# A change to a kernel

A Trainium2 kernel in Tile. Each change is traced through the code before it is run; then its result is given, and at the end why.

## The inputs

From the reference program:

~~~python
kernel_name = 'mk_flamingo_gated_d2_seqx_r4_3807a4'
~~~

The reference program's inputs, by name, type and shape:

~~~text
x: float32 [16, 256, 256]
ctx_1024: float32 [16, 256, 256]
g_xattn: float32 [2]
g_ffn: float32 [2]
L0_xattn_Wq: float32 [256, 256]
L0_xattn_bq: float32 [256]
L0_xattn_Wk: float32 [256, 256]
L0_xattn_bk: float32 [256]
L0_xattn_Wv: float32 [256, 256]
L0_xattn_bv: float32 [256]
L0_xattn_Wo: float32 [256, 256]
L0_xattn_bo: float32 [256]
L0_ffn_gate_w: float32 [8, 256]
L0_ffn_w1: float32 [8, 256, 896]
L0_ffn_w2: float32 [8, 896, 256]
L0_ffn_w3: float32 [8, 256, 896]
L1_xattn_Wq: float32 [256, 256]
L1_xattn_bq: float32 [256]
L1_xattn_Wk: float32 [256, 256]
L1_xattn_bk: float32 [256]
L1_xattn_Wv: float32 [256, 256]
L1_xattn_bv: float32 [256]
L1_xattn_Wo: float32 [256, 256]
L1_xattn_bo: float32 [256]
L1_ffn_router_weight: float32 [16, 256]
L1_ffn_e_bias: float32 [16]
L1_ffn_gate_w: float32 [16, 128, 256]
L1_ffn_up_w: float32 [16, 128, 256]
L1_ffn_down_w: float32 [16, 256, 128]
L1_ffn_sh_gate_w: float32 [256, 256]
L1_ffn_sh_up_w: float32 [256, 256]
L1_ffn_sh_down_w: float32 [256, 256]
~~~

## The kernel

This version passes the check below. Parts that the changes do not touch are left out, as marked.

~~~python
import math
from contextlib import ExitStack
import concourse.bass as bass
import concourse.tile as tile
from concourse import mybir
from concourse.masks import make_identity
from concourse._compat import with_exitstack
F32 = mybir.dt.float32
F16 = mybir.dt.float16
BF16 = mybir.dt.bfloat16
I32 = mybir.dt.int32
U32 = mybir.dt.uint32
AF = mybir.ActivationFunctionType
ALU = mybir.AluOpType
AX = mybir.AxisListType
PSUM = bass.MemoryType.PSUM
DRAM = bass.MemoryType.DRAM
P = 128
B, S, D = 16, 256, 256
NH, DH = 16, 16
NT = B * S // P
E0, F0, CAP = 8, 896, 80
FC = F0 // P
CR = 256
# ... lines 25 to 28 left out
PG = 256
GB = (8, 8)
NPA = tuple(4 * g + 16 for g in GB)
NPG = sum(NPA)
SEGE = (1, 3, 5, 7, 9, 11, 13, 14, 15)
WS = 64.0
EPS = 1e-5
TCK = dict(schedule_with_timeline_sim=True)
HP = 300
PB = (2, 1, 2, 2, 1)
EX, EX2 = 3, 2
WA, WB, WE = 0.5, 1.0, 0.5
SEG = 2
NB = 3
NV = 3
NX = 7
M0 = 9
MQ = 33
SH0 = 27
SHQ = 2
PL = (1, 1)
LA = 3
NX16 = 4
PX = 4
F1 = (4, 4, 5, 5, 6, 6, 7, 7, 8, 12, 13, 13, 14, 14, 15, 15, 16, 16, 17, 18)
PGQ = 12
W0 = 19
class Net:
    def __init__(self, ctx, tc, t):
        self.ctx, self.tc, self.nc, self.t = ctx, tc, tc.nc, t
        nc = self.nc
        self.cp = ctx.enter_context(tc.tile_pool(name="cp", bufs=1))
        self.dp = ctx.enter_context(tc.tile_pool(name="dp", bufs=1, space=DRAM))
        cp = self.cp
        self.ident = cp.tile([P, P], F32, tag="ident", name="ident")
        make_identity(nc, self.ident)
        self.identh = cp.tile([P, P], F16, tag="identh", name="identh")
        nc.vector.tensor_copy(self.identh, self.ident)
        self.negh = cp.tile([P, 8], F32, tag="negh", name="negh")
        nc.vector.memset(self.negh, -0.5)
        graw = cp.tile([P, 4], F32, tag="graw", name="graw")
        nc.sync.dma_start(graw, t["g"])
        self.tg = cp.tile([P, 4], F32, tag="tg", name="tg")
        nc.scalar.activation(self.tg, graw, AF.Tanh)
        self.tgw = cp.tile([P, 4], F32, tag="tgw", name="tgw")
        nc.vector.tensor_scalar(self.tgw, self.tg, 1.0 / WS, None, ALU.mult)
        self.x1q, self.scq = [], []
        self.X, self.crs, self.env, self.st, self.cnt = {}, {}, {}, {}, {}
        self.sx = None
    def tl(self, tag, shape, dt, name, bufs=1, sxb=1):
        n = self.cnt[tag] = self.cnt.get(tag, -1) + 1
        if self.sx is not None and n % 2:
            return self.sx.tile(shape, dt, tag=tag, name=name, bufs=sxb)
        return (self.pp if tag == "PT" else self.sp).tile(shape, dt, tag=tag, name=name, bufs=bufs)
    def dma(self, out, in_):
        return self.nc.sync.dma_start(out, in_)
    def rowsof(self, ap, b):
        return ap[b * S : b * S + S].rearrange("(t p) d -> p t d", p=P)
    def load_x(self, b, src):
        x = self.xp.tile([P, 2, D], F32, tag="X", name=f"X_{b}_{src.name if hasattr(src, 'name') else id(src)}")
        self.dma(x, src if len(src.shape) == 3 else self.rowsof(src, b))
        self.X[b] = x
    def fill(self, dst, r0, r1, c=1280):
        for r in range(r0, r1, c):
            n = min(c, r1 - r) // P
            self.dma(dst[r : r + n * P].rearrange("(c p) d -> p c d", p=P), self.zf.unsqueeze(1).broadcast_to([P, n, 2 * D]))
    def setup_moe(self):
        nc, cp, t = self.nc, self.cp, self.t
        self.tri = cp.tile([P, 2, P], BF16, tag="tri", name="tri")
        nc.vector.memset(self.tri, 1.0)
        nc.gpsimd.affine_select(self.tri[:, 0, :], self.tri[:, 0, :], pattern=[[1, P]], compare_op=ALU.is_ge, fill=0.0, base=0, channel_multiplier=-1)
        self.io8 = cp.tile([P, E0], F32, tag="io8", name="io8")
        nc.gpsimd.iota(self.io8, pattern=[[1, E0]], base=0, channel_multiplier=0, allow_small_or_imprecise_dtypes=True)
        g0 = cp.tile([P, 2, E0], F32, tag="g0", name="g0")
        nc.sync.dma_start(g0, t["gateT"].rearrange("(c p) e -> p c e", p=P))
        self.gT0 = cp.tile([P, 2, 2, E0], F16, tag="gT0", name="gT0")
        nc.scalar.activation(self.gT0[:, 0], g0, AF.Copy, scale=WS)
        nc.vector.scalar_tensor_tensor(self.gT0[:, 1], g0, WS, self.gT0[:, 0], ALU.mult, ALU.subtract)
        self.zb = cp.tile([P, B, 2, 2], F32, tag="zb", name="zb")
        nc.gpsimd.iota(self.zb.rearrange("p b i k -> p (b i k)"), pattern=[[P, 4 * B]], base=0, channel_multiplier=1, allow_small_or_imprecise_dtypes=True)
        self.rows = cp.tile([P, B, 2, 2], I32, tag="rows", name="rows")
        self.rowg = cp.tile([P, B, 2, 2], I32, tag="rowg", name="rowg")
        self.cw = cp.tile([P, B, 2, 2], F32, tag="cw", name="cw")
        self.XS0 = self.dp.tile([T0 + E0 * B * CAP, 2 * D], F16, tag="XS0", name="XS0")
        self.YD = self.dp.tile([P + E0 * B * CAP, D], F32, tag="YD", name="YD")
        self.WD = [[self.dp.tile([P, 6, D], F16, tag=f"WD{e}_{f}", name=f"WD{e}_{f}") for f in range(FC)] for e in range(E0)]
        self.dma(self.YD[:P], self.zf.bitcast(F32))
    def setup_moe1(self):
        nc, cp, t = self.nc, self.cp, self.t
        V = nc.vector
        rr = cp.tile([P, 2, E1], F32, tag="rr", name="rr")
        nc.sync.dma_start(rr, t["rwT"].rearrange("(c p) e -> p c e", p=P))
        self.rT = cp.tile([P, 2, 2, E1], F16, tag="rT", name="rT")
        nc.scalar.activation(self.rT[:, 0], rr, AF.Copy, scale=WS)
        V.scalar_tensor_tensor(self.rT[:, 1], rr, WS, self.rT[:, 0], ALU.mult, ALU.subtract)
        self.eb = cp.tile([P, E1], F32, tag="eb", name="eb")
        nc.sync.dma_start(self.eb, t["ebias"])
        self.io16 = cp.tile([P, E1], F32, tag="io16", name="io16")
        nc.gpsimd.iota(self.io16, pattern=[[1, E1]], base=0, channel_multiplier=0, allow_small_or_imprecise_dtypes=True)
        self.pidx = cp.tile([P, 1], F32, tag="pidx", name="pidx")
        nc.gpsimd.iota(self.pidx, pattern=[[1, 1]], base=0, channel_multiplier=1, allow_small_or_imprecise_dtypes=True)
        self.gtie = cp.tile([P, 2, NG, NG], F32, tag="gtie", name="gtie")
        V.memset(self.gtie, 1.0)
        nc.gpsimd.affine_select(self.gtie[:, 0], self.gtie[:, 0], pattern=[[1, NG], [-1, NG]], compare_op=ALU.is_ge, fill=0.0, base=-1, channel_multiplier=0)
        nc.gpsimd.affine_select(self.gtie[:, 1], self.gtie[:, 1], pattern=[[-1, NG], [1, NG]], compare_op=ALU.is_ge, fill=0.0, base=-1, channel_multiplier=0)
        self.cw1 = cp.tile([P, NT, K1], F32, tag="cw1", name="cw1")
        self.rows1 = cp.tile([P, NT, K1], I32, tag="rows1", name="rows1")
        self.pst = cp.tile([P, 4, E1], F32, tag="pst", name="pst")
        V.memset(self.pst, 0.0)
        self.XN1 = self.dp.tile([NT * P, 2 * D], F16, tag="XN1", name="XN1")
        self.XS1 = self.dp.tile([NPG * PG, 2 * D], F16, tag="XS1", name="XS1")
        self.Y1 = self.dp.tile([NPG * PG, D], F32, tag="Y1", name="Y1")
        self.WD1 = self.dp.tile([E1, P, 3, 2, D], F16, tag="WD1", name="WD1")
        self.pid, self.todo = {}, []
    def setup_dram(self):
        dp = self.dp
        self.DR1 = [dp.tile([2, 3, D, S], F16, tag=f"DR1_{b}", name=f"DR1_{b}") for b in range(B)]
        self.VD1, self.X1D, self.X2D, self.X3D = ([dp.tile([P, 2, D], F32, tag=f"{n}_{b}", name=f"{n}_{b}") for b in range(B)] for n in ("VD1", "X1D", "X2D", "X3D"))
        self.zf = self.cp.tile([P, 2 * D], F16, tag="zf", name="zf")
        self.nc.vector.memset(self.zf, 0.0)
    def ln(self, x, nm, n=2):
        nc, sp = self.nc, self.sp
        st = sp.tile([P, n, 6], F32, tag="lnst", name=f"lnst_{nm}")
        mv = sp.tile([P, n, 2], F32, tag="lnmv", name=f"lnmv_{nm}")
        for i in range(n):
            nc.vector.bn_stats(st[:, i, :], x[:, i, :])
            nc.vector.bn_aggr(mv[:, i, :], st[:, i, :])
        ve = sp.tile([P, n], F32, tag="lnve", name=f"lnve_{nm}")
        nc.vector.tensor_scalar(ve, mv[:, :, 1], EPS, None, ALU.add)
        rs = sp.tile([P, n], F32, tag="lnrs", name=f"lnrs_{nm}")
        nc.gpsimd.tensor_tensor(rs, ve, self.negh[:, :n], ALU.pow)
        xn = sp.tile([P, n, D], F32, tag="lnxn", name=f"lnxn_{nm}")
        for i in range(n):
            nc.vector.tensor_scalar(xn[:, i, :], x[:, i, :], mv[:, i, 0:1], rs[:, i : i + 1], ALU.subtract, ALU.mult)
        return xn
    def split16(self, src, tag, nm, bufs=1):
        nc = self.nc
        s16 = self.tl(tag, [P, 2, 2, D], F16, f"{tag}_{nm}", bufs)
        nc.scalar.activation(s16[:, :, 0, :], src, AF.Copy)
        nc.gpsimd.tensor_tensor(s16[:, :, 1, :], src, s16[:, :, 0, :], ALU.subtract)
        return s16
    def to_t(self, s16, tag, nm, bufs=1):
        dst = self.tl(tag, [P, 4, S], F16, f"{tag}_{nm}", bufs)
        for i in range(2):
            self.nc.sync.dma_start_transpose(dst[:, :, i * P : i * P + P], s16[:, i].rearrange("p h d -> p (h d)"))
        return dst
    def logits(self, pl, xT, w):
        for i in range(2):
            k = 0
            for cc in range(2):
                for a, x in ((0, 0), (1, 0), (0, 1)):
                    self.nc.tensor.matmul(pl[:, i, :], xT[:, 2 * a + cc, i * P : i * P + P], w[:, x, cc, :], start=k == 0, stop=k == 5)
                    k += 1
    def route0(self, b):
        nc, sp, psp = self.nc, self.sp, self.psM
        V = nc.vector
        nm = f"r0_{b}"
        x16 = self.split16(self.ln(self.X.pop(b), nm), "x16", nm, NX16)
        yield
        xT = self.to_t(x16, "xT", nm)
        yield
        pl = psp.tile([P, 2, E0], F32, tag="psm", name=f"pl_{nm}")
        self.logits(pl, xT, self.gT0)
        mx = sp.tile([P, 2], F32, tag="rmx", name=f"mx_{nm}")
        V.tensor_reduce(mx, pl, AX.X, ALU.max)
        pe = sp.tile([P, 2, E0], F32, tag="rpe", name=f"pe_{nm}")
        V.tensor_tensor(pe, pl, mx.unsqueeze(2).broadcast_to([P, 2, E0]), ALU.subtract)
        nc.scalar.activation(pe, pe, AF.Exp, scale=1.0 / WS)
        sm = sp.tile([P, 2], F32, tag="rsm", name=f"sm_{nm}")
# ... lines 198 to 200 left out
        v8 = sp.tile([P, 2, 8], F32, tag="rv8", name=f"v8_{nm}")
        i8 = sp.tile([P, 2, 8], U32, tag="ri8", name=f"i8_{nm}")
# ... lines 203 to 205 left out
        ix = sp.tile([P, 2, 2], F32, tag="rix", name=f"ix_{nm}")
        V.tensor_copy(ix, i8[:, :, :2])
        mk = sp.tile([P, 2, 2, E0], F32, tag="rmk", name=f"mk_{nm}")
        for i in range(2):
            V.tensor_tensor(mk[:, i], self.io8.unsqueeze(1).broadcast_to([P, 2, E0]), ix[:, i, :].unsqueeze(2).broadcast_to([P, 2, E0]), ALU.is_equal)
        mb = sp.tile([P, 2, E0], BF16, tag="rmb", name=f"mb_{nm}")
        V.tensor_tensor(mb, mk[:, :, 0, :], mk[:, :, 1, :], ALU.add)
        yield
        pc = psp.tile([P, 2, E0], F32, tag="psm", name=f"pc_{nm}")
# ... lines 215 to 217 left out
        cnt = sp.tile([P, 2, E0], F32, tag="rcn", name=f"cnt_{nm}")
        V.tensor_copy(cnt, pc)
        kp = sp.tile([P, 2, E0], F32, tag="rkp", name=f"kp_{nm}")
        V.scalar_tensor_tensor(kp, cnt, float(CAP), mb, ALU.is_le, ALU.mult)
        V.tensor_tensor(kp, kp, cnt, ALU.mult)
        pk = sp.tile([P, 2, 2], F32, tag="rpk", name=f"pk_{nm}")
# ... lines 224 to 226 left out
        kk = sp.tile([P, 2, 2], F32, tag="rkk", name=f"kk_{nm}")
# ... lines 228 to 232 left out
        if thr < CAP:
            V.tensor_scalar(pk, pk, float(thr), float((E0 - 1) * CR), ALU.is_gt, ALU.mult)
            V.tensor_tensor(ix, ix, pk, ALU.add)
        V.scalar_tensor_tensor(ix, ix, float(T0 + b * CAP + c0 * (E0 - 1) * CR - 1), self.zb[:, b], ALU.add, ALU.subtract)
        V.tensor_tensor(ix, ix, kk, ALU.mult)
        V.tensor_tensor(ix, ix, self.zb[:, b], ALU.add)
# ... lines 239 to 241 left out
        for i in range(2):
            for k in range(2):
                self.scq.append((self.XS0, self.rows[:, b, i, k : k + 1], x16[:, i], "scatter0"))
    def drain(self, n):
        for i in range(n):
            if self.scq:
                self.scatter(*self.scq.pop(0))
            yield
    def scatter(self, dst, idx, src, group):
        inst = self.nc.gpsimd.indirect_dma_start(out=dst, out_offset=bass.IndirectOffsetOnAxis(ap=idx, axis=0), in_=src.rearrange("p h d -> p (h d)"), in_offset=None)
        self.tc.declare_no_dep(inst.ins, group=group, reason="scatters write distinct rows")
        self.tc.add_to_no_dep_group(group, inst.ins)
        self.tc.declare_no_dep(inst.ins, group=group.replace("scatter", "load"), reason="blocks are loaded once all of their rows are written")
    def combine0(self, b):
        nc = self.nc
        self.load_x(b, self.X1D[b])
        x = self.X[b]
        n = P + E0 * CR * (((b + 1) * CAP - 1) // CR + 1)
        yield
        for i in range(2):
            for k in range(2):
                g = self.sp.tile([P, D], F32, tag="cg", name=f"cg_{b}_{i}_{k}", bufs=3)
                nc.gpsimd.indirect_dma_start(out=g, out_offset=None, in_=self.YD[:n], in_offset=bass.IndirectOffsetOnAxis(ap=self.rowg[:, b, i, k : k + 1], axis=0))
                nc.vector.scalar_tensor_tensor(x[:, i], g, self.cw[:, b, i, k : k + 1], x[:, i], ALU.mult, ALU.add)
                yield
    def glu(self, pu, hT, sl, silu=False):
        nc = self.nc
        if silu:
            nc.scalar.activation(sl, pu[:, 0], AF.Silu, scale=1.0 / WS)
            nc.vector.scalar_tensor_tensor(sl, pu[:, 1], 1.0 / WS, sl, ALU.mult, ALU.mult)
        else:
            nc.scalar.activation(sl, pu[:, 0], AF.Tanh, scale=0.5 / WS)
            nc.vector.scalar_tensor_tensor(sl, sl, 1.0, pu[:, 0], ALU.add, ALU.mult)
            nc.vector.scalar_tensor_tensor(sl, sl, 0.5 / WS / WS, pu[:, 1], ALU.mult, ALU.mult)
        nc.scalar.activation(hT[:, 0], sl, AF.Copy)
        nc.gpsimd.tensor_tensor(hT[:, 1], sl, hT[:, 0], ALU.subtract)
    def moe0(self):
        nc, tc, t = self.nc, self.tc, self.t
        V = nc.vector
        with ExitStack() as c:
            sp = c.enter_context(tc.tile_pool(name="m0", bufs=2, side="right", reuse_waits="tile"))
            seq = [(ch, e, f) for ch in range(NC0) for e in range(E0) for f in range(FC)]
            raws, w13, w2, xg = {}, {}, {}, {}
            def load_raw(n):
                if n < E0 * FC:
                    ch, e, f = seq[n]
                    r = sp.tile([P, 3, D], F32, tag="raw", name=f"raw_{n}")
                    for i, k in enumerate(("w1", "w3")):
                        self.dma(r[:, i].rearrange("p (c j) -> p c j", j=P), t[k][e, :, f * P : f * P + P].rearrange("(c p) j -> p c j", p=P))
                    self.dma(r[:, 2], t["w2"][e, f * P : f * P + P, :])
                    raws[n] = r
            def load_w(n):
# ... lines 294 to 296 left out
                a = w13[n] = sp.tile([P, 2, 2, D], F16, tag="w13", name=f"w13_{n}", bufs=LA + 2)
                b = w2[n] = sp.tile([P, 2, D], F16, tag="w2", name=f"w2_{n}", bufs=FC + LA + 2)
# ... lines 299 to 304 left out
                nc.scalar.activation(a[:, 0], r[:, :2], AF.Copy, scale=WS)
                V.scalar_tensor_tensor(a[:, 1], r[:, :2], WS, a[:, 0], ALU.mult, ALU.subtract)
                nc.scalar.activation(b[:, 0], r[:, 2], AF.Copy, scale=WS)
                V.scalar_tensor_tensor(b[:, 1], r[:, 2], WS, b[:, 0], ALU.mult, ALU.subtract)
                self.dma(wd[:, :4], a.rearrange("p a n d -> p (a n) d"))
                self.dma(wd[:, 4:], b)
            def load_x(n):
                if n < len(seq) and seq[n][2] == 0:
                    ch, e, f = seq[n]
                    x = xg[ch, e] = sp.tile([P, 4, CR], F16, tag="xg", name=f"xg_{ch}_{e}")
                    r0 = T0 + (ch * E0 + e) * CR
                    i = nc.sync.dma_start_transpose(x, self.XS0[r0 : r0 + CR])
                    tc.add_to_no_dep_group("load0", i.ins)
            def up(n, hT):
                ch, e, f = seq[n]
                w, x = w13.pop(n), xg[ch, e]
                pu = self.psU.tile([P, 2, CR], F32, tag="pu", name=f"pu0_{n}")
                for i in range(2):
                    k = 0
                    for cc in range(2):
                        for a, h in ((0, 0), (0, 1), (1, 0)):
                            nc.tensor.matmul(pu[:, i], w[:, a, i, cc * P : cc * P + P], x[:, 2 * h + cc], start=k == 0, stop=k == 5)
                            k += 1
                sl = sp.tile([P, CR], F32, tag="sl", name=f"sl0_{n}")
                self.glu(pu, hT[:, :, f], sl)
            def down(n0, hT):
                ch, e, f = seq[n0]
                py = self.psY.tile([P, 2, D], F32, tag="pu", name=f"py0_{n0}")
                m = 0
                for j in range(2):
                    k = 0
                    for f in range(FC):
                        for a, h in ((0, 0), (0, 1), (1, 0)):
                            nc.tensor.matmul(py[:, j], hT[:, a, f, j * P : j * P + P], w2[n0 + f][:, h, :], start=k == 0, stop=k == 3 * FC - 1)
                            k += 1
                            m += 1
                            if m % 6 == 0 and m < 6 * FC:
                                yield
                for f in range(FC):
                    w2.pop(n0 + f)
                ys = sp.tile([P, 2, D], F32, tag="ys", name=f"ys0_{n0}")
                nc.scalar.activation(ys, py, AF.Copy, scale=1.0 / WS)
                r0 = P + (ch * E0 + e) * CR
                self.dma(self.YD[r0 : r0 + CR].rearrange("(c p) d -> p c d", p=P), ys)
                yield
# ... lines 350 to 356 left out
            for n in range(len(seq) + FC):
                load_raw(n + LA + 2)
                load_w(n + LA)
                if n % FC == 0:
                    load_x(n + FC)
                    hp = hT if n else None
                    if n < len(seq):
                        hT = sp.tile([P, 2, FC, CR], F16, tag="hT", name=f"hT0_{n}")
                    dn = down(n - FC, hp) if n else None
                if n < len(seq):
                    up(n, hT)
                yield
                if dn:
                    next(dn)
                yield
    def route1(self, b):
        nc, sp = self.nc, self.sp
        nm = f"r1_{b}"
        x = self.X.pop(b)
        self.dma(self.X2D[b], x)
        x16 = self.split16(self.ln(x, nm), "x16", nm, NX16)
        self.dma(self.XN1[b * S : b * S + S].rearrange("(t p) d -> p t d", p=P), x16.rearrange("p t h d -> p t (h d)"))
        yield
        xT = self.to_t(x16, "xT", nm)
        yield
        pl = self.psM.tile([P, 2, E1], F32, tag="psm", name=f"pl_{nm}")
        self.logits(pl, xT, self.rT)
        if not self.x1q:
            self.sc1 = sp.tile([P, 2 * SEG, E1], F32, tag="gsc", name=f"sc_{nm}")
        nc.scalar.activation(self.sc1[:, 2 * len(self.x1q) : 2 * len(self.x1q) + 2], pl, AF.Exp, scale=-1.0 / WS)
        self.x1q.append(x16)
        yield
        if b in SEGE:
            q, self.x1q = self.x1q, []
            yield from self.place1(sp, self.psM, 2 * (b + 1) - 2 * len(q), q)
    def place1(self, sp, psp, t0, q):
        nc = self.nc
        V = nc.vector
        n = 2 * len(q)
        nm = f"g1_{t0}"
        def tl(shape, tag, dt=F32):
            return sp.tile(shape, dt, tag=f"g{tag}", name=f"{tag}_{nm}", bufs=1)
        sc = self.sc1[:, :n]
        V.tensor_scalar(sc, sc, 1.0, None, ALU.add)
        V.reciprocal(sc, sc)
        sb = tl([P, n, E1], "sb")
        V.tensor_tensor(sb, sc, self.eb.unsqueeze(1).broadcast_to([P, n, E1]), ALU.add)
        s4 = sb.rearrange("p t (g c) -> p t g c", c=4)
        a = tl([P, 6, n, NG], "a")
        s2 = sb.rearrange("p t (g h c) -> p (t g) h c", h=2, c=2)
        ap = a.rearrange("p k t g -> p k (t g)")
        for h in range(2):
            V.tensor_tensor(ap[:, 2 * h], s2[:, :, h, 0], s2[:, :, h, 1], ALU.max)
            V.tensor_tensor(ap[:, 2 * h + 1], s2[:, :, h, 0], s2[:, :, h, 1], ALU.min)
        V.tensor_tensor(ap[:, 4], ap[:, 0], ap[:, 2], ALU.max)
        V.tensor_tensor(ap[:, 5], ap[:, 0], ap[:, 2], ALU.min)
        V.tensor_tensor(ap[:, 1], ap[:, 1], ap[:, 3], ALU.max)
        V.tensor_tensor(ap[:, 5], ap[:, 5], ap[:, 1], ALU.max)
        V.tensor_tensor(ap[:, 4], ap[:, 4], ap[:, 5], ALU.add)
        gs = a[:, 4]
        yield
        c = tl([P, 2, n, NG * NG], "c")
        gj = gs.unsqueeze(2).broadcast_to([P, n, NG, NG])
        gi = gs.unsqueeze(3).broadcast_to([P, n, NG, NG])
# ... lines 421 to 425 left out
        V.tensor_scalar(a[:, 1], a[:, 0], 2.0, None, ALU.is_lt)
        ms = tl([P, n, E1], "ms")
        V.tensor_tensor(ms.rearrange("p t (g c) -> p t g c", c=4), s4, a[:, 1].unsqueeze(3).broadcast_to([P, n, NG, 4]), ALU.mult)
        V.tensor_scalar(ms, ms, 0.0, None, ALU.add)
        yield
        v8 = tl([P, n, 8], "v8")
        i8 = tl([P, n, 8], "i8", U32)
        for i in range(n):
            V.max(v8[:, i], ms[:, i])
            V.max_index(i8[:, i], v8[:, i], ms[:, i])
        ix = tl([P, n, K1], "ix")
        V.tensor_copy(ix, i8[:, :, :K1])
        em = tl([P, n, K1, E1], "em")
# ... lines 439 to 445 left out
        pc = psp.tile([P, n + 1, E1], F32, tag="psm", name=f"pc_{nm}")
# ... lines 447 to 465 left out
        need, npn, lo, hi, base, d, u, z = (st[:, i] for i in range(8))
# ... lines 467 to 499 left out
    def make_proj(self, L, idx, tp, after=None):
        nc, t, wp, sp = self.nc, self.t, self.wp, self.sp
        whl = wp.tile([P, 2, len(idx), 2, D], F16, tag=f"whl{L}", name=f"whl{L}")
        raws = {}
        for i in idx:
            raws[i] = tp.tile([P, 2, D], F32, tag=f"wraw{L}{i}", name=f"wraw{L}_{i}")
# ... lines 506 to 508 left out
        bqkv = wp.tile([P, 3, 2], F32, tag=f"bqkv{L}", name=f"bqkv{L}")
# ... lines 510 to 514 left out
        bo = tp.tile([1, D], F32, tag=f"bo{L}", name=f"bo{L}")
        self.dma(bo, t[f"bo{L}"])
        bob = wp.tile([64, D + P], F16, tag=f"bob{L}", name=f"bob{L}")
# ... lines 518 to 520 left out
        pb = self.psM.tile([P, 512], F32, tag="psm", name=f"pb{L}")
# ... lines 522 to 528 left out
    def proj(self, L, ps, wi, xh, xl):
        w = self.env[L][0][wi]
        for oc in range(2):
            n = 0
            for kc in range(2):
                for a, x in ((0, xh), (0, xl), (1, xh)):
                    self.nc.tensor.matmul(ps[:, oc, :], w[:, a, kc, oc * P : oc * P + P], x[:, kc, :], start=n == 0, stop=n == 5)
                    n += 1
            yield
    def split_qk(self, L, ps, wi, dr, nm):
        nc, sp = self.nc, self.sp
        bqkv = self.env[L][1]
        qb = sp.tile([P, 2, S], F32, tag="qb", name=f"qb_{nm}")
# ... lines 542 to 549 left out
        h = sp.tile([P, 2, 2, S], F16, tag="st2", name=f"st2_{nm}")
# ... lines 551 to 555 left out
    def load_ctx(self, b):
        if b < B and b not in self.crs:
            self.crs[b] = self.xp.tile([P, 2, S], F32, tag="cr", name=f"cr_{b}", bufs=2)
            self.dma(self.crs[b], self.t["ctxT"].rearrange("(c p) s -> p c s", p=P)[:, :, b * S : b * S + S])
    def ctx_split(self, b):
        nc = self.nc
        self.load_ctx(b)
        self.load_ctx(b + 1)
        cr = self.crs.pop(b)
        ch = self.sp.tile([P, 2, S], F16, tag="ch", name=f"ch_{b}")
        cl = self.sp.tile([P, 2, S], F16, tag="cl", name=f"cl_{b}")
        nc.scalar.activation(ch, cr, AF.Copy)
        nc.gpsimd.tensor_tensor(cl, cr, ch, ALU.subtract)
        return ch, cl
    def kv(self, L, b, c, dr, VZ):
# ... lines 571 to 573 left out
        pk = self.psM.tile([P, 2, S], F32, tag="psm", name=f"pk{L}_{b}")
        yield from self.proj(L, pk, 1, ch, cl)
        self.split_qk(L, pk, 1, dr, f"k{L}_{b}")
        pv = self.psM.tile([P, 2, S], F32, tag="psm", name=f"pv{L}_{b}")
# ... lines 578 to 591 left out
    def kv1(self, b):
        yield from self.kv(1, b, self.cst.pop(b), self.DR1[b], None)
    def attn_setup(self):
        nc, tc, t = self.nc, self.tc, self.t
        self.setup_dram()
        self.wp = wp = self.ctx2.enter_context(tc.tile_pool(name="wp", bufs=1))
        self.xp = self.ctx2.enter_context(tc.tile_pool(name="xp", bufs=NX))
        self.sp = self.ctx2.enter_context(tc.tile_pool(name="sp", bufs=2))
        self.pp = self.qx.enter_context(tc.tile_pool(name="pp", bufs=4))
        self.dq = self.ctx2.enter_context(tc.tile_pool(name="dq", bufs=3, space=DRAM))
        self.psT = self.px.enter_context(tc.tile_pool(name="psT", bufs=PB[0], space=PSUM))
        self.psA = self.px.enter_context(tc.tile_pool(name="psA", bufs=PB[1], space=PSUM))
        self.psM = self.px.enter_context(tc.tile_pool(name="psM", bufs=PB[2], space=PSUM))
        with tc.tile_pool(name="tp", bufs=1, side="right", reuse_waits="tile") as tp:
            self.load_x(0, t["x"])
            self.make_proj(0, (1, 0, 2, 3), tp, lambda i: self.load_ctx(0))
            self.rope = wp.tile([P, 3, S], F32, tag="rope", name="rope")
# ... lines 609 to 614 left out
            self.mk = mk = wp.tile([P, 2, P], F32, tag="mk", name="mk")
# ... lines 616 to 619 left out
            self.nmk = nmk = wp.tile([P, 3, P], F32, tag="nmk", name="nmk")
# ... lines 621 to 624 left out
            for i in range(NV):
                vz = self.pp.tile([P, 2, NH, 32], F32, bufs=1, tag=f"vz{i}", name=f"vz_{i}")
# ... lines 627 to 631 left out
            one = tp.tile([2, 8, S], F16, tag="one", name="one")
            nc.gpsimd.memset(one, 1.0)
            for i in range(NB):
                qk = self.pp.tile([113, 2, 8, S], F16, bufs=1, tag=f"qk{i}", name=f"qk_{i}")
# ... lines 636 to 638 left out
    def stage_a(self, L, b, fill):
        nc, sp = self.nc, self.sp
        it = L * B + b
        QK, VZ = self.QKb[it % NB], self.VZb[it % NV]
        dr = self.DR1[b] if L else self.dq.tile([2, 3, D, S], F16, tag="dr", name=f"dr_{b}")
# ... lines 644 to 652 left out
        xT = self.to_t(self.split16(self.ln(self.X[b], f"a{L}_{b}"), "a16", f"{L}_{b}"), "aT", f"{L}_{b}")
# ... lines 654 to 658 left out
        pq = self.psM.tile([P, 2, S], F32, tag="psm", name=f"pq{L}_{b}")
# ... lines 660 to 666 left out
    def stage_b(self, L, b):
        nc, tc, sp = self.nc, self.tc, self.sp
        QK, VZ = self.st[L * B + b]
        def score(hp, hf, qc, n):
            return QK[64 * hf : 64 * hf + 48, 0, hp, qc * P : qc * P + P], QK[64 * hf : 64 * hf + 48, 1, hp, :n]
        for gr in range(2):
            nm = sp.tile([P, 2, 2, 4], F32, tag="nm", name=f"nm{L}_{b}_{gr}")
            for qc in range(2):
                n = P if L == 1 and qc == 0 else S
                nh = 2 * S // n
                for h2 in range(4 // nh):
                    ss = [self.psE.tile([P, nh, n], F32, tag="pss", name=f"s{L}_{b}_{gr}_{qc}_{h2}_{hf}") for hf in range(2)]
# ... lines 679 to 682 left out
                    for hf in range(2):
# ... lines 684 to 686 left out
                        jk = sp.tile([P, S], BF16, tag="jk", name=f"jk{L}_{b}_{gr}_{qc}_{h2}_{hf}")
# ... lines 688 to 694 left out
            m16 = sp.tile([P, 2, 8], F16, tag="m16", name=f"m16{L}_{b}_{gr}")
            nc.vector.tensor_scalar(m16, nm.rearrange("p c f h -> p c (f h)"), -1.0 if L else 1.0, None, ALU.mult)
            pm = self.psM.tile([8, 2, P], F16, tag="psm", name=f"pm{L}_{b}_{gr}")
            for qc in range(2):
                nc.tensor.transpose(pm[:, qc, :], m16[:, qc], self.identh)
            mt = sp.tile([8, S], F16, tag="mt", name=f"mt{L}_{b}_{gr}")
# ... lines 701 to 705 left out
    def stage_c(self, L, b):
        nc, sp = self.nc, self.sp
        QK, VZ = self.st[L * B + b]
        def score(g, j, kc, q0):
            r0 = 64 * (j // 2)
            return QK[r0 : r0 + 49, 1, 2 * g + j % 2, kc * P : kc * P + P], QK[r0 : r0 + 49, 0, 2 * g + j % 2, q0:]
        OT = [None, None]
        PTs = {}
        av = [None]
        def avm(g):
            if g % 2 == 0:
                av[0] = self.psA.tile([P, 2, S], F32, tag="psa", name=f"av{L}_{b}_{g}")
            a = av[0]
            for kc in range(2):
                q0 = P if L == 1 and kc == 1 else 0
                for j in range(4):
                    nc.tensor.matmul(a[32 * j : 32 * j + 32, g % 2, q0:], VZ[:, kc, 8 * (j // 2) + 2 * g + j % 2, :], PTs[g, kc][:, j, q0:], start=kc == 0, stop=kc == 1)
                yield
            if g % 2 == 1:
                o = OT[g // 2] = self.tl("OT", [P, 2, S], F32, f"OT{L}_{b}_{g}", 3)
                nc.scalar.activation(o, a, AF.Copy)
        for g in range(4):
            for kc in range(2):
                PT = PTs[g, kc] = self.tl("PT", [P, 4, S], F32, f"PT{L}_{b}_{g}_{kc}", 4, PX)
                q0 = kc * P if L else 0
                nh = 2
                ss = [self.psT.tile([P, nh, S - q0], F32, tag="pss", name=f"t{L}_{b}_{g}_{kc}_{i}") for i in range(4 // nh)]
# ... lines 733 to 738 left out
                if L == 0:
                    blk = PT[:, :, kc * P : kc * P + P]
                    nc.gpsimd.tensor_tensor(blk, blk, self.mk[:, kc : kc + 1, :].broadcast_to([P, 4, P]), ALU.mult)
                    continue
                for qc in range(kc, 2):
                    blk = PT[:, :, qc * P : qc * P + P]
                    sg = 1 if qc == kc else -1
                    nc.gpsimd.affine_select(blk, blk, pattern=[[0, 4], [sg, P]], compare_op=ALU.is_ge, fill=0.0, base=0, channel_multiplier=-sg)
            if g > 0:
                yield from avm(g - 1)
        yield from avm(3)
        self.st[L * B + b] = OT
    def stage_e(self, L, b, post):
        nc, sp = self.nc, self.sp
        OT = self.st.pop(L * B + b)
        w, bqkv, bob = self.env[L]
        O = self.tl("O", [P, 2, D], F32, f"O{L}_{b}")
        for i in range(2):
            po = self.psM.tile([P, 4, P], F32, tag="psm", name=f"pn{L}_{b}_{i}")
# ... lines 758 to 760 left out
            rec = sp.tile([P, NH, 1], F32, tag="rec", name=f"rec{L}_{b}_{i}")
# ... lines 762 to 767 left out
        po = self.psM.tile([P, 2, S], F32, tag="psm", name=f"po{L}_{b}")
        x = self.X[b]
        for i in range(2):
            n = 0
            for cc in range(2):
                for a, h in ((0, 0), (0, 1), (1, 0)):
                    nc.tensor.matmul(po[:, i, :], oT[:, 2 * h + cc, i * P : i * P + P], w[3][:, a, cc, :], start=n == 0, stop=False)
                    n += 1
            nc.tensor.matmul(po[:, i, :], bob[:, D:], bob[:, :D], start=False, stop=True)
            nc.vector.scalar_tensor_tensor(x[:, i], po[:, i, :], self.tgw[:, 2 * L : 2 * L + 1], x[:, i], ALU.mult, ALU.add)
            yield
        if not post:
            self.dma(self.rowsof(self.t["out"], b), x)
            self.X.pop(b)
        elif L == 0:
            self.dma(self.X1D[b], x)
    def shared(self, b):
        nc, sp = self.nc, self.sp
        xT = self.tl("xT", [P, 4, S], F16, f"shx_{b}")
        nc.sync.dma_start_transpose(xT, self.XN1[b * S : b * S + S])
        self.load_x(b + B, self.X2D[b])
        x = self.X.pop(b + B)
        yield
        hs = []
        for h in range(2):
            pu = self.psU.tile([P, 2, S], F32, tag="pu", name=f"shu_{b}_{h}")
            for n in range(2):
                k = 0
                for cc in range(2):
                    for a, v in ((0, 0), (0, 1), (1, 0)):
                        nc.tensor.matmul(pu[:, n], self.SH[:, h, n, a, cc * P : cc * P + P], xT[:, 2 * v + cc], start=k == 0, stop=k == 5)
                        k += 1
            hT = sp.tile([P, 2, S], F16, tag=("ch", "cl")[h], name=f"shh_{b}_{h}")
            sl = self.tl("qs2", [P, 2, S], F32, f"shs_{b}_{h}")
            self.glu(pu, hT, sl[:, 0])
            hs.append(hT)
            yield
        py = self.psY.tile([P, 2, D], F32, tag="pu", name=f"shy_{b}")
        for j in range(2):
            k = 0
            for h in range(2):
                for a, v in ((0, 0), (0, 1), (1, 0)):
                    nc.tensor.matmul(py[:, j], hs[h][:, a, j * P : j * P + P], self.SH[:, h, 2, v, :], start=k == 0, stop=k == 5)
                    k += 1
        nc.vector.scalar_tensor_tensor(x, py, self.tgw[:, 3:4], x, ALU.mult, ALU.add)
        self.dma(self.X3D[b], x)
        yield
    def m1_setup(self):
        nc = self.nc
        sh = self.wp.tile([P, 2, 4, 2, D], F16, tag="whl0", name="SH")
        self.SH = sh.rearrange("p a b c d -> p (a b c d)")[:, : 12 * D].rearrange("p (e n a d) -> p e n a d", e=2, n=3, a=2)
        for e in range(E1, -1, -2):
            for n in range(3):
                raw = self.xp.tile([P, 2, D], F32, tag="cr", name=f"raw1_{e}_{n}", bufs=2)
                self.dma(raw, self.t["wm1"][:, e : e + 2, n])
                w = self.SH[:, :, n] if e == E1 else self.sp.tile([P, 2, 2, D], F16, tag="st2", name=f"w1s_{e}_{n}")
                nc.scalar.activation(w[:, :, 0], raw, AF.Copy, scale=WS)
                nc.vector.scalar_tensor_tensor(w[:, :, 1], raw, WS, w[:, :, 0], ALU.mult, ALU.subtract)
                if e < E1:
                    self.dma(self.WD1.rearrange("e p n a d -> p e n a d")[:, e : e + 2, n], w)
                yield
    def close_group(self, i):
        nc, V = self.nc, self.nc.vector
        V.memset(self.pst[:, 0], 0.0)
        V.memset(self.pst[:, 2], float(sum(NPA[: i + 1])))
        pe = self.sp.tile([P, E1 + 1], F32, tag="gpe", name=f"gpe_{i}", bufs=1)
        V.tensor_tensor(pe[:, :E1], self.pst[:, 3], self.io16, ALU.mult)
        V.tensor_reduce(pe[:, E1:], pe[:, :E1], AX.X, ALU.add)
        pp = self.psM.tile([1, P], F32, tag="psm", name=f"gpp_{i}")
        nc.tensor.transpose(pp, pe[:, E1:], self.ident)
        self.pid[i] = self.cp.tile([1, P], I32, tag=f"pid{i}", name=f"pid_{i}")
        V.tensor_copy(self.pid[i], pp)
    def pages(self, g, psU, psY, W1=None):
        nc, sp = self.nc, self.mp
        V = nc.vector
# ... lines 843 to 846 left out
        for b in SEGE:
            if b0 <= b < b0 + GB[g]:
                nt = (b + 1 - b0) * S * K1
                segs.append((2 * a, 2 * b + 2, min(np_, (nt + E1 * (PG - 1)) // PG)))
                a = b + 1
        segs[-1] = (*segs[-1][:2], np_)
        xts, wbs = {}, {}
        def load(k):
            if k >= np_ or k % 2:
                return
            xT = xts[k // 2] = sp.tile([P, 4, 2 * PG], F16, tag="xT1", name=f"m1x_{p0 + k}", bufs=3)
            i = nc.sync.dma_start_transpose(xT, self.XS1[(p0 + k) * PG : (p0 + k + 2) * PG])
            self.tc.add_to_no_dep_group("load1", i.ins)
        def loadw(k):
            if k >= np_:
                return
            ww = sp.tile([P, 6 * D + 2], F16, tag="wb", name=f"m1wb_{p0 + k}", bufs=5)
            w = ww[:, : 6 * D]
            wbs[k] = w.rearrange("p (n a d) -> p n a d", n=3, a=2)
            if W1 is None:
                v = nc.sync.value_load(self.pid[g][:, p0 + k : p0 + k + 1], min_val=0, max_val=E1 - 1)
                self.dma(w, self.WD1.rearrange("e p n a d -> e p (n a d)")[bass.ds(v, 1)].rearrange("o p n -> p (o n)"))
            else:
                ids = ww[0:1, 6 * D :].bitcast(I32)
                V.tensor_copy(ids, self.pid[g][:, p0 + k : p0 + k + 1])
                v = V.value_load(ids, min_val=0, max_val=E1 - 1)
                V.tensor_copy(w, W1[:, bass.ds(v, 1), :].rearrange("p a n -> p (a n)"))
        def up(k):
            xT, wb = xts[k // 2], wbs[k]
            pu = psU.tile([P, 2, PG], F32, tag="pu", name=f"m1pu_{p0 + k}")
            h = k % 2 * PG
            for n in range(2):
                i = 0
                for cc in range(2):
                    for a, x in ((0, 0), (0, 1), (1, 0)):
                        nc.tensor.matmul(pu[:, n], wb[:, n, a, cc * P : cc * P + P], xT[:, 2 * x + cc, h : h + PG], start=i == 0, stop=i == 5)
                        i += 1
            sl = sp.tile([P, PG], F32, tag="sl1", name=f"m1sl_{p0 + k}", bufs=2)
            hT = sp.tile([P, 2, PG], F16, tag="hT1", name=f"m1hT_{p0 + k}", bufs=3)
            self.glu(pu, hT, sl, W1 is not None)
            return hT
        def down(k, hT):
            wb = wbs.pop(k)
            py = psY.tile([P, 2, D], F32, tag="pu", name=f"m1py_{p0 + k}")
            for j in range(2):
                for i, (a, x) in enumerate(((0, 0), (0, 1), (1, 0))):
                    nc.tensor.matmul(py[:, j], hT[:, a, j * P : j * P + P], wb[:, 2, x, :], start=i == 0, stop=i == 2)
            ys = sp.tile([P, 2, D], F32, tag="ys1", name=f"m1ys_{p0 + k}", bufs=2)
            nc.scalar.activation(ys, py, AF.Copy, scale=1.0 / WS)
            r0 = (p0 + k) * PG
            self.dma(self.Y1[r0 : r0 + PG].rearrange("(c p) d -> p c d", p=P), ys)
# ... lines 898 to 901 left out
        for k in range(np_ + 1):
            load(k + 4)
            loadw(k + 4)
            if k < np_:
                hT = up(k)
            yield
            if k:
                down(k - 1, prev)
                while segs and segs[0][2] <= k:
                    a, b, bd = segs.pop(0)
                    self.todo += [(tt, p0 + bd) for tt in range(a, b)]
                if self.todo and k % 2:
                    self.comb(*self.todo.pop(0))
            prev = hT
            yield
    def comb(self, tt, bound):
        nc, sp = self.nc, self.mp
        b = tt // 2
        if tt % 2 == 0:
            self.load_x(b + 2 * B, self.X3D[b])
        xt = self.X[b + 2 * B][:, tt % 2, :]
        for k in range(K1):
            g = sp.tile([P, D], F32, tag="g1", name=f"m1g_{tt}_{k}", bufs=4)
            nc.gpsimd.indirect_dma_start(out=g, out_offset=None, in_=self.Y1[: bound * PG], in_offset=bass.IndirectOffsetOnAxis(ap=self.rows1[:, tt, k : k + 1], axis=0))
            nc.vector.scalar_tensor_tensor(xt, g, self.cw1[:, tt, k : k + 1], xt, ALU.mult, ALU.add)
        if tt % 2:
            self.dma(self.rowsof(self.t["out"], b), self.X.pop(b + 2 * B))
def chain(*gs):
    for g in gs:
        yield from g
def take(g, n):
    for _ in range(n):
        try:
            next(g)
        except StopIteration:
            return
        yield
def merge(gens):
    live = [[g[0], 0, g[1], *(g[2:] or (0.0, 1.0))] for g in gens]
    while live:
        e = min(live, key=lambda v: v[3] + (v[4] - v[3]) * (v[1] + 1) / v[2])
        try:
            next(e[0])
            e[1] += 1
        except StopIteration:
            live.remove(e)
@with_exitstack
def net_kernel(ctx, tc, t, phases=(0, 1, 2, 3)):
    net = Net(ctx, tc, t)
    top = max(phases)
    with ExitStack() as net.ctx2, ExitStack() as net.qx, ExitStack() as net.px, ExitStack() as right:
        net.attn_setup()
        early = ExitStack()
        net.psE = early.enter_context(tc.tile_pool(name="psE", bufs=EX, space=PSUM))
        net.px.callback(early.close)
        net.sx = early.enter_context(tc.tile_pool(name="sxE", bufs=1, side="right", reuse_waits="tile"))
        moe = m1 = pg = None
        sh = []
        shn = 0
        nit = B if top < 2 else 2 * B
        for it in range(nit + 4 + PL[1]):
            if it == M0 and top > 0:
                early.close()
                net.psE, net.sx = net.psT, None
                net.psU = early.enter_context(tc.tile_pool(name="psU", bufs=PB[3], space=PSUM))
                net.psY = early.enter_context(tc.tile_pool(name="psY", bufs=PB[4], space=PSUM))
                moe = net.moe0()
            gens = []
            if it < nit:
                L, b = divmod(it, B)
                fl = []
                if top > 0 and it < 4:
                    n0 = E0 * CAP * B // 4
                    fl.append((net.XS0, T0 + it * n0, T0 + (it + 1) * n0))
                if top > 2:
                    for u, v in enumerate(F1):
                        if v == it and u * 1280 < NPG * PG:
                            fl.append((net.XS1, u * 1280, min(NPG * PG, (u + 1) * 1280)))
                gens.append((net.stage_a(L, b, fl), 10 - 6 * L, 0.0, WA))
                if L == 0 and top > 1:
                    gens.append((net.kv1(b), 4, WA, 1.0))
            if 0 <= it - 1 < nit:
                L, b = divmod(it - 1, B)
                gens.append((net.stage_b(L, b), 18 - 4 * L, 0.0, WB))
            if 0 <= it - 2 < nit:
                L, b = divmod(it - 2, B)
                gens.append((net.stage_c(L, b), 24, 0.0, 1.0))
            if 0 <= it - 3 < nit:
                L, b = divmod(it - 3, B)
                post = top > 2 * L
                e = net.stage_e(L, b, post)
                if post and not PL[L]:
                    e = chain(e, (net.route0, net.route1)[L](b))
                gens.append((e, 6 if not post or PL[L] else 12, 0.0, 1.0))
            if 0 <= it - 4 < nit:
                L, b = divmod(it - 4, B)
                if top > 2 * L and PL[L]:
                    gens.append(((net.route0, net.route1)[L](b), 6, 0.0, 1.0))
            if B <= it + 1 < nit:
                gens.append((net.combine0(it + 1 - B), 5, 0.0, 1.0))
            if net.scq:
                n = 8 if it > B + 4 else 4
                gens.append((net.drain(n), n, 0.0, 1.0))
            if moe and it < B + 12:
                gens.append((take(moe, MQ), MQ, 0.0, 1.0))
            if it == SH0 and top > 2:
                for _ in moe:
                    pass
                net.mp = right.enter_context(tc.tile_pool(name="mp", bufs=1, side="right", reuse_waits="tile"))
                sh = m1_shared(net)
            if it == W0 and top > 2:
                m1 = net.m1_setup()
            if m1 and it < W0 + 7:
                gens.append((take(m1, 4), 4, 0.0, 1.0))
            if it == B + GB[0] + 4 and top > 2:
                net.close_group(0)
                gens.append((net.drain(16), 12, 0.0, 1.0))
            if it == 2 * B + 2 and top > 2:
                net.qx.close()
                wq = net.ctx2.enter_context(tc.tile_pool(name="w1p", bufs=1, reuse_waits="tile"))
                W1 = wq.tile([P, E1, 6 * D], F16, tag="W1", name="W1")
                for e in range(0, E1, 4):
                    net.dma(W1[:, e : e + 4], net.WD1[e : e + 4].rearrange("e p n a d -> p e (n a d)"))
            if it == B + GB[0] + 5 and top > 2:
                pg = net.pages(0, net.psU, net.psY)
            if pg:
                gens.append((take(pg, PGQ), PGQ, 0.0, 1.0))
            if it >= SH0 and top > 2:
                k = min(SHQ, it - 2 * B + 13 - PL[1] - shn)
                shn += k
                gens.append((take(sh, 4 * k), 4 * k + 1, 0.0, 1.0))
            merge(gens)
        while net.scq:
            for _ in net.drain(1):
                pass
# ... lines 1037 to 1044 left out
        if top > 2:
            net.close_group(1)
            net.px.close()
            psU = right.enter_context(tc.tile_pool(name="psU3", bufs=4, space=PSUM, reuse_waits="tile"))
            psY = right.enter_context(tc.tile_pool(name="psY3", bufs=4, space=PSUM, reuse_waits="tile"))
            for _ in net.pages(1, psU, psY, W1):
                pass
            while net.todo:
                net.comb(*net.todo.pop(0))
def m1_shared(net):
    for b in range(B):
        yield from net.shared(b)
def layout(inputs):
    import numpy as np
    f = {k: np.asarray(v) for k, v in inputs.items()}
    a = {}
    a["x"] = f["x"].reshape(B * S, D)
    a["ctxT"] = f["ctx_1024"].reshape(B * S, D).T
    g = np.stack([f["g_xattn"][0], f["g_ffn"][0], f["g_xattn"][1], f["g_ffn"][1]])
    a["g"] = np.broadcast_to(g[None], (P, 4))
    for L in range(2):
        ws = [f[f"L{L}_xattn_W{n}"] for n in "qkvo"]
        ws = [w.T for w in ws] if L else ws
        bs = [f[f"L{L}_xattn_b{n}"] for n in "qkv"]
        byd = np.arange(D).reshape(NH, DH).T.reshape(-1)
        byg = np.arange(D).reshape(2, 4, 2, DH).transpose(1, 0, 2, 3).reshape(-1)
        a[f"wa{L}"] = np.stack([ws[0][:, byd], ws[1][:, byd], ws[2], ws[3][byg]])
        a[f"b{L}"] = np.stack([bs[0][byd], bs[1][byd], bs[2][byg]])
        a[f"bo{L}"] = f[f"L{L}_xattn_bo"][None]
    a["gateT"] = f["L0_ffn_gate_w"].T
    for n in ("w1", "w2", "w3"):
        a[n] = f[f"L0_ffn_{n}"]
    a["rwT"] = f["L1_ffn_router_weight"].T
    a["ebias"] = np.broadcast_to(f["L1_ffn_e_bias"][None], (P, E1))
    def upw(w, ne):
        return w.T.reshape(2, P, ne, P).transpose(1, 2, 0, 3).reshape(P, ne, D)
    g1, u1 = (upw(f[f"L1_ffn_{k}"].reshape(E1 * I1, D), E1) for k in ("gate_w", "up_w"))
    sg, su = (upw(f[f"L1_ffn_{k}"], 2) for k in ("sh_gate_w", "sh_up_w"))
    d1 = f["L1_ffn_down_w"].transpose(2, 0, 1)
    sd = f["L1_ffn_sh_down_w"].T.reshape(2, P, D).transpose(1, 0, 2)
    a["wm1"] = np.concatenate([np.stack([g1, u1, d1], 2), np.stack([sg, su, sd], 2)], 1)
    half = DH // 2
    inv = (1.0 / np.float32(10000.0) ** (np.arange(half, dtype=np.float32) / np.float32(half))).astype(np.float32)
    ang = np.arange(S, dtype=np.float32)[None, :] * inv[:, None]
    cs, sn = np.cos(ang).astype(np.float32), np.sin(ang).astype(np.float32)
    a["rope"] = np.stack([np.repeat(v, NH, axis=0) for v in (cs, -sn, sn)])
    return {k: np.ascontiguousarray(v) for k, v in a.items()}
def build(arrays, phases=(0, 1, 2, 3)):
    import concourse.bacc as bacc
    nc = bacc.Bacc("TRN2", target_bir_lowering=False, num_devices=1)
    t = {n: nc.dram_tensor(f"in_{n}", a.shape, mybir.dt.from_np(a.dtype), kind="ExternalInput").ap() for n, a in arrays.items()}
    t["out"] = nc.dram_tensor("out_0", (B * S, D), F32, kind="ExternalOutput").ap()
    with tile.TileContext(nc, **TCK) as tc:
        net_kernel(tc, t, phases)
    return nc
def kernel(**inputs):
    from concourse.bass_utils import run_bass_kernel_spmd as run
    arrays = layout(inputs)
    nc = build(arrays)
    r = run(nc, [{f"in_{n}": a for n, a in arrays.items()}], core_ids=[0])
    return r.results[0]["out_0"].reshape(B, S, D)
~~~

## The check

Each version is built for the chip and then run in the instruction-level simulator with its race detector on. The run must end, and the outputs must be finite and agree with the reference within bounds. A version can fail by a data race, a semaphore race, a deadlock, NaN or inf, wrong values, a read of memory that it has not written, or a refusal by the build. The simulator fills memory that was never written with NaN and refuses most reads of bytes that still belong to an earlier tile. Tile gives a tile its slot at its first write; tiles of one tag take their slots in the order in which the code first writes them, while other ready work may be reordered; a deadlock over slots is found when the kernel is built. The race detector takes semaphore waits and drains, with what follows from them, as order. Queue order serves between TensorE's matmuls and transposes, except in the row-tile case below; on another engine it does not order a compute instruction's write after an earlier compute instruction's read, whatever the distance. It also counts as data races, when nothing orders them, two engines on one PSUM bank and 32-partition quadrant, reads included; two matmuls from different row tiles of one tiling mode into one bank and quadrant; and two Pool instructions in which different Q7 cores both read or both write the same 16 partitions, the cores being counted from each operand's start partition. A wait on an engine's compute instruction covers its earlier compute instructions. Most reads of SBUF or PSUM bytes last written under another tensor's name are refused, padding included.

## Change 1, to the kernel above

~~~diff
--- before.py
+++ after.py
@@ -53,6 +53,9 @@
 F1 = (4, 4, 5, 5, 6, 6, 7, 7, 8, 12, 13, 13, 14, 14, 15, 15, 16, 16, 17, 18)
 PGQ = 12
 W0 = 19
+SHD = 8
+LOE = 1
+CBM = 1
 class Net:
     def __init__(self, ctx, tc, t):
         self.ctx, self.tc, self.nc, self.t = ctx, tc, tc.nc, t
@@ -139,7 +142,7 @@
         self.XS1 = self.dp.tile([NPG * PG, 2 * D], F16, tag="XS1", name="XS1")
         self.Y1 = self.dp.tile([NPG * PG, D], F32, tag="Y1", name="Y1")
         self.WD1 = self.dp.tile([E1, P, 3, 2, D], F16, tag="WD1", name="WD1")
-        self.pid, self.todo = {}, []
+        self.pid, self.todo, self.glus = {}, [], 0
     def setup_dram(self):
         dp = self.dp
         self.DR1 = [dp.tile([2, 3, D, S], F16, tag=f"DR1_{b}", name=f"DR1_{b}") for b in range(B)]
@@ -264,7 +267,7 @@
                 nc.gpsimd.indirect_dma_start(out=g, out_offset=None, in_=self.YD[:n], in_offset=bass.IndirectOffsetOnAxis(ap=self.rowg[:, b, i, k : k + 1], axis=0))
                 nc.vector.scalar_tensor_tensor(x[:, i], g, self.cw[:, b, i, k : k + 1], x[:, i], ALU.mult, ALU.add)
                 yield
-    def glu(self, pu, hT, sl, silu=False):
+    def glu(self, pu, hT, sl, silu=False, lo=0):
         nc = self.nc
         if silu:
             nc.scalar.activation(sl, pu[:, 0], AF.Silu, scale=1.0 / WS)
@@ -274,7 +277,9 @@
             nc.vector.scalar_tensor_tensor(sl, sl, 1.0, pu[:, 0], ALU.add, ALU.mult)
             nc.vector.scalar_tensor_tensor(sl, sl, 0.5 / WS / WS, pu[:, 1], ALU.mult, ALU.mult)
         nc.scalar.activation(hT[:, 0], sl, AF.Copy)
-        nc.gpsimd.tensor_tensor(hT[:, 1], sl, hT[:, 0], ALU.subtract)
+        self.glus += 1
+        e = nc.vector if lo and self.glus % lo == 0 else nc.gpsimd
+        e.tensor_tensor(hT[:, 1], sl, hT[:, 0], ALU.subtract)
     def moe0(self):
         nc, tc, t = self.nc, self.tc, self.t
         V = nc.vector
@@ -373,9 +378,10 @@
         nc, sp = self.nc, self.sp
         nm = f"r1_{b}"
         x = self.X.pop(b)
-        self.dma(self.X2D[b], x)
         x16 = self.split16(self.ln(x, nm), "x16", nm, NX16)
-        self.dma(self.XN1[b * S : b * S + S].rearrange("(t p) d -> p t d", p=P), x16.rearrange("p t h d -> p t (h d)"))
+        if b < SHD:
+            self.dma(self.X2D[b], x)
+            self.dma(self.XN1[b * S : b * S + S].rearrange("(t p) d -> p t d", p=P), x16.rearrange("p t h d -> p t (h d)"))
         yield
         xT = self.to_t(x16, "xT", nm)
         yield
@@ -389,6 +395,8 @@
         if b in SEGE:
             q, self.x1q = self.x1q, []
             yield from self.place1(sp, self.psM, 2 * (b + 1) - 2 * len(q), q)
+        if b >= SHD:
+            yield from self.shared_mlp(b, x, xT)
     def place1(self, sp, psp, t0, q):
         nc = self.nc
         V = nc.vector
@@ -782,12 +790,14 @@
         elif L == 0:
             self.dma(self.X1D[b], x)
     def shared(self, b):
-        nc, sp = self.nc, self.sp
         xT = self.tl("xT", [P, 4, S], F16, f"shx_{b}")
-        nc.sync.dma_start_transpose(xT, self.XN1[b * S : b * S + S])
+        self.nc.sync.dma_start_transpose(xT, self.XN1[b * S : b * S + S])
         self.load_x(b + B, self.X2D[b])
         x = self.X.pop(b + B)
         yield
+        yield from self.shared_mlp(b, x, xT)
+    def shared_mlp(self, b, x, xT):
+        nc, sp = self.nc, self.sp
         hs = []
         for h in range(2):
             pu = self.psU.tile([P, 2, S], F32, tag="pu", name=f"shu_{b}_{h}")
@@ -883,7 +893,7 @@
                         i += 1
             sl = sp.tile([P, PG], F32, tag="sl1", name=f"m1sl_{p0 + k}", bufs=2)
             hT = sp.tile([P, 2, PG], F16, tag="hT1", name=f"m1hT_{p0 + k}", bufs=3)
-            self.glu(pu, hT, sl, W1 is not None)
+            self.glu(pu, hT, sl, W1 is not None, LOE)
             return hT
         def down(k, hT):
             wb = wbs.pop(k)
@@ -910,7 +920,7 @@
                 while segs and segs[0][2] <= k:
                     a, b, bd = segs.pop(0)
                     self.todo += [(tt, p0 + bd) for tt in range(a, b)]
-                if self.todo and k % 2:
+                if self.todo and k % CBM == 0:
                     self.comb(*self.todo.pop(0))
             prev = hT
             yield
@@ -996,7 +1006,7 @@
             if 0 <= it - 4 < nit:
                 L, b = divmod(it - 4, B)
                 if top > 2 * L and PL[L]:
-                    gens.append(((net.route0, net.route1)[L](b), 6, 0.0, 1.0))
+                    gens.append(((net.route0, net.route1)[L](b), 6 + 3 * L, 0.0, 1.0))
             if B <= it + 1 < nit:
                 gens.append((net.combine0(it + 1 - B), 5, 0.0, 1.0))
             if net.scq:
@@ -1027,7 +1037,7 @@
             if pg:
                 gens.append((take(pg, PGQ), PGQ, 0.0, 1.0))
             if it >= SH0 and top > 2:
-                k = min(SHQ, it - 2 * B + 13 - PL[1] - shn)
+                k = min(SHQ, SHD - shn, it - 2 * B + 13 - PL[1] - shn)
                 shn += k
                 gens.append((take(sh, 4 * k), 4 * k + 1, 0.0, 1.0))
             merge(gens)
@@ -1052,7 +1062,7 @@
             while net.todo:
                 net.comb(*net.todo.pop(0))
 def m1_shared(net):
-    for b in range(B):
+    for b in range(SHD):
         yield from net.shared(b)
 def layout(inputs):
     import numpy as np
~~~

### Trace

1. The diff, hunk by hunk.
- Constants `SHD = 8`, `LOE = 1`, `CBM = 1`.
- `setup_moe1` adds the counter `self.glus`.
- `glu` gains `lo`; the subtract into `hT[:, 1]` goes to VectorE when `lo` is set.
- `route1` stores `X2D[b]` and `XN1` only for b < 8; the `X2D` store moves behind `ln`.
- `route1` calls `shared_mlp(b, x, xT)` for b >= 8: tags `xT`, `X`, `pu` (psU, psY), `ch`/`cl`, `qs2`, DRAM `X3D[b]`.
- `shared` is split into the loads and `shared_mlp`.
- `pages.up` passes `LOE`.
- `comb` runs on every k >= 1: reads `Y1[: bound * PG]` and `X3D[b]`; tags `X`, `g1`.
- Merge weight of `route1` goes from 6 to 9.
- `k` is capped by `SHD - shn`; `m1_shared` runs b = 0..7.

2. Is `self.glus` set before use? `glu` increments it on every call, first from `moe0` at it = 9. The call of `setup_moe1` is left out; its position is not guessed. The printed lines show no misordering.

3. The VectorE subtract. With lo = 1 every page uses it: fp32 `sl` and fp16 `hT[:, 0]` in SBUF, output fp16 in SBUF, all from partition 0. Among its VectorE neighbours are the `scalar_tensor_tensor` writing `sl` before it and the next page's ops on the other `sl1` slot. Both inputs share a start quadrant, so the Vector hang of the Trainium skill's "VectorE: DVE Perf Modes" cannot arise. Tile tracks the read of `hT[:, 0]` written by ScalarE.

4. Timeline. nit = 32, it runs 0..36. `route1(b)` runs at it = 20 + b, so b = 8..15 at it = 28..35. `m1_setup` starts at it = 19 with e = E1, so `SH` is written in its first three steps, long before it = 28. `psU`/`psY` live from it = 9 until `net.px.close()` after the loop; the last `shared_mlp(15)` is at it = 35.

5. The cap. k = min(2, 8 − shn, it − 20 − shn). it = 27: 2, shn 2; 28: 2; 29: 2; 30: min(2, 2, 4) = 2, shn 8; it >= 31: k = 0, `take(sh, 0)` ends at once. `shared` still yields four times per batch, matching `4 * k`. It reads `XN1`/`X2D` for b <= 7 only, written at it <= 27; batch 0 and 1 at it = 27, batch 7 at it = 30. The only printed reader of `XN1` and `X2D` is `shared`; lines 1037 to 1044 are left out.

6. Does `comb` read `X3D[b]` before it is written? `pages(0)` starts at it = 16 + 8 + 5 = 29, 12 steps per iteration, two per k, so 6 values of k each: k 0..5 at it 29, 6..11 at 30, 12..17 at 31, 18..23 at 32. np_ = 48. K1 and E1 are left out. If E1 = 16 (as `io16`, `4 * g + 16` suggest) and 8 batches fill 32 pages, K1 = 4, and the first bound is (2·256·4 + 16·255) // 256 = 23. Then the first `comb` is at k = 23, it = 32, after `X3D[0..7]` (it <= 30). Group 1 combines run after the loop, behind `X3D[15]` at it = 35. Doubling the rate leaves `segs[0][2] <= k` after `down(k - 1)` untouched, so `Y1[: bound * PG]` is written.

7. Values. `ln` writes `xn`, not `x`, so `x` is the content formerly stored to `X2D`; `xT` from `to_t(x16)` has the same four blocks as the transposed `XN1` load, and `logits` indexes it as `2 * a + cc` just as `shared_mlp` uses `2 * v + cc`. The result `x + tgw·py` is unchanged.

8. Tag `xT` in it = 28, 29, 30, where `route1(b >= 8)` and `shared` both run. `self.sx` is None after it = 9, so `tl("xT", ...)` takes `sp` with `bufs=1`: one slot. Before the change each user read `xT` briefly: `route1` wrote it in step 2 and read it last in step 3; `shared` writes in step 1, reads in steps 2 and 3. Now `route1(8)` reads it in steps 3, 4, 5 (8 is not in SEGE). Merge keys are (n+1)/9 for both generators (weights 9 and 4·2 + 1 = 9); ties go to `route1`, earlier in the list. Order at it = 28:
- R1: `ln`, split. S1: writes `shx_2` (slot).
- R2: writes `xT_r1_8`, waits for `shx_2` release. S2: h = 0 matmuls read `shx_2`.
- R3: `logits` read `xT_r1_8`. S3: h = 1 reads `shx_2`.
The passing version at weights 6 and 9 had S1 .11, R1 .17, S2 .22, R2 .33, S3 .33, S4 .44, R3 .5: no reader of the new tile before the last reader of the old one. Now R3 is traced before S3. That alone is a data wait, and ready work may be reordered, so S3 can be scheduled ahead of R3. Does a slot tie them?

9. Slots between R and S. Continuing:
- R4: `shared_mlp(8)` h = 0: `shu_8_0`, `ch` tile, `qs2` tile. S4: `shy_2`, store.
- R5: h = 1 of batch 8 reads `xT_r1_8`. S5: writes `shx_3`, after R5.
- R6: down. S6, S7 read `shx_3`.
No cycle for batch 8, provided S3's `qs2` is not behind work needing `psm`; `stage_a`'s use is left out.

10. it = 29, b = 9, in SEGE. R1..R3 and S1..S4 as before; R4 and R5 are `place1` yields (two printed, more possibly left out). S5 (key 5/9) writes `shx_5`, needing the slot held by `xT_r1_9`, whose last readers are `shared_mlp(9)`. R6 finishes `place1` and traces h = 0 of batch 9 at the earliest; then S6 traces `shu_5_0`, reading `shx_5`; R7 traces `shu_9_1`, reading `xT_r1_9`. `shu_9_1` is of tag `pu` in psU and is first written after `shu_5_0` in code order. `shu_5_0` waits for `shx_5`; `shx_5` waits for release of `xT_r1_9`; that release waits for the matmuls writing `shu_9_1`, which come after `shu_5_0`. The one-slot `qs2` is ordered the same way, but the `pu` order alone closes the cycle. More yields in `place1` only push `shu_9_1` later, after `shu_5_0`.

11. Remaining places: `X` (7 slots) holds `x` longer, while `shared` loads vanish from it = 31; the sum depends on omitted lines. No new tiles, so space is unchanged.

12. Weighing. Steps 3 to 7 close. Step 10 gives a slot cycle at it = 29 on `xT` (one slot) and the write order of `pu`, independent of schedule and resting on printed lines. It is found at build, before any simulation. The forecast is a deadlock.

Verdict before the run: it deadlocks (chance of passing: 6 in 100).

### Result

The version deadlocked.

~~~text
DeadlockException: Deadlock detected!
Tile cg_15_1_1_23766 (needed by I-23769, InstDMACopy from kernel.py::267) is waiting for a slot of tag 'cg' of pool 'sp' (bufs=3); all of that tag's slots are held by cg_15_0_0_23308, cg_15_0_1_23527, cg_15_1_0_23666.
Tile shx_5_22553 (needed by I-22554, InstDmaTransposeAnt from kernel.py::794) is waiting for a slot of tag 'xT' of pool 'sp' (bufs=1); all of that tag's slots are held by xT_r1_9_22230.
Tile m1wb_9_22842 (needed by I-22852, InstDMACopy from kernel.py::87) is waiting for a slot of tag 'wb' of pool 'mp' (bufs=5); all of that tag's slots are held by m1wb_4_22102, m1wb_5_22261, m1wb_6_22408, m1wb_7_22567, m1wb_8_22672.
Tile m1x_10_22991 (needed by I-22992, InstDmaTransposeAnt from kernel.py::868) is waiting for a slot of tag 'xT1' of pool 'mp' (bufs=3); all of that tag's slots are held by m1x_4_22100, m1x_6_22406, m1x_8_22670.
Tile X_22_X2D_6_129_23042 (needed by I-23043, InstDMACopy from kernel.py::87) is waiting for a slot of tag 'X' of pool 'xp' (bufs=7); all of that tag's slots are held by X_10_X1D_10_117_19556, X_11_X1D_11_118_20468, X_12_X1D_12_119_20905, X_13_X1D_13_120_21538, X_14_X1D_14_121_22207, X_21_X2D_5_128_22555, X_9_X1D_9_116_18639.
If the tiles on a line above must be live at the same time, raise bufs= for their tag or give some of them another tag.
  line 1113, in kernel: nc = build(arrays)
  line 1107, in build: with tile.TileContext(nc, **TCK) as tc:
~~~

## Trying a fix

Step 10 found it: `shx_5` waits for the one `xT` slot, held by `xT_r1_9`. The `cg`, `X`, `wb` and `xT1` lines are queued work behind that cycle. The repair must trace `shared` only after `route1` ends; chaining the generators does so without another buffer.

~~~diff
--- before.py
+++ after.py
@@ -1007,4 +1007,5 @@
                 L, b = divmod(it - 4, B)
                 if top > 2 * L and PL[L]:
+                    ri = len(gens)
                     gens.append(((net.route0, net.route1)[L](b), 6 + 3 * L, 0.0, 1.0))
             if B <= it + 1 < nit:
@@ -1040,5 +1041,6 @@
                 k = min(SHQ, SHD - shn, it - 2 * B + 13 - PL[1] - shn)
                 shn += k
-                gens.append((take(sh, 4 * k), 4 * k + 1, 0.0, 1.0))
+                if k > 0:
+                    gens[ri] = (chain(gens[ri][0], take(sh, 4 * k)), 9 + 4 * k, 0.0, 1.0)
             merge(gens)
         while net.scq:
~~~

At it = 27 to 30 `route1` is exhausted before `shared` writes `xT`, so the last read of each `xT` tile is traced before the next first write. `X` stays at six `X1D` tiles plus one `X2D` tile, within 7, and no space is added. The weight of 17 traces `route1` earlier against users of `psm`, some in left-out lines; that and a hidden race in the changed work are the risks. Passing is likely. Chance of passing: 80 in 100.

The patched version passed the check.

The run confirms that ending `route1` before `shared` in the trace removes the cycle for the check; the patched version was not run on a chip. It cures the fault and keeps every part of the change except, at it = 27 to 30, the weight of 9 and the interleaving of the two generators. At it = 27 `route1(7)` does not call `shared_mlp`, so the chaining there is more than this fault needs. "must trace `shared` only after `route1` ends" is too strong: a second slot for `xT` would also break this wait. Whether `psm` users in left-out lines shift is not shown.

## Why change 1 failed

The rule that decides the case comes from the check: tiles of one tag are first written in code order. In the failing version the one-slot `xT` and the tag `pu` were ordered against each other, because `shared_mlp` reads the older `xT` tile for a `pu` tile that stands behind one fed by the newer. The message does not name that `pu` link; it is read from the code. In the original kernel `route1` last read `xT` in `logits`, so no `pu` tile was computed from the `xT` tile of `route1`.

On a chip. The build stops while the instructions are being ordered, so no program exists and nothing reaches a chip.

The trace in hindsight. Step 10 decided it, on the single slot that step 8 supplied. Step 5 gives the iterations in which `shared` runs, 27 to 30, and its recount holds; the patch covers exactly those.

Step 6 rested on guessed E1 and K1, and steps 2, 9 and 11 partly on left-out lines. The patched version keeps the `glus` counter, the `comb` rate and the longer life of `X`, and passes, so for the check none of these is a fault of its own. It changes the order of the `qs2` writes along with `xT`, so it does not test `qs2` alone.

To carry over. When a change moves a tile's last read later across yields of a merged generator, list the other users of its tag. Replay the merge order for a tag whose slots can all be held at once, above all a one-slot tag, and check whether the old tile's last reader writes a tag in code order behind a reader of the new tile.
